# A change to a kernel

A Trainium2 kernel in raw Bass. Each change is traced through the code before it is run; then its result is given, and at the end why.

## The inputs

From the reference program:

~~~python
kernel_name = 'mk_xattn_ffn_d2_seqx_r4_3a98b7'
~~~

The reference program's inputs, by name, type and shape:

~~~text
x: float32 [4, 512, 512]
ctx_2048: float32 [4, 512, 512]
mask_BxS2_bk0: bool [4, 512]
L0_ffn_gate_w: float32 [1408, 512]
L0_ffn_up_w: float32 [1408, 512]
L0_ffn_down_w: float32 [512, 1408]
L0_ffn_gate_s: float32 [1408]
L0_ffn_up_s: float32 [1408]
L0_ffn_down_s: float32 [512]
L1_ffn_w_gate: float32 [2048, 512]
L1_ffn_w_up: float32 [2048, 512]
L1_ffn_w_down: float32 [512, 2048]
~~~

## The kernel

This version passes the check below. Parts that the changes do not touch are left out, as marked.

~~~python
import concourse.bass as bass
from concourse import mybir
from contextlib import ExitStack
T, D, B, S2 = 2048, 512, 4, 512
I0, I1 = 1408, 2048
P = 128
NT = T // P
TPB = NT // B
KD = D // P
C0, C1 = I0 // P, I1 // P
FP8_MAX, ACT_FLOOR, W_FLOOR = 448.0, 1e-4, 1e-6
Q_EPS, LN_EPS = 1e-5, 1e-5
# ... lines 13 to 15 left out
EXPONENT = 0x7F800000
# ... lines 17 to 19 left out
def fused_blocks(nc, x, ctx_t, ctx_n, mask, gate_t, up_t, down_t, gate_s, up_s, down_s,
                 wg_t, wu_t, wd_t, had512, had128, eye, half, out):
    fp32, bf16, fp16 = mybir.dt.float32, mybir.dt.bfloat16, mybir.dt.float16
    i32, u8 = mybir.dt.int32, mybir.dt.uint8
    ALU = mybir.AluOpType
    ACT = mybir.ActivationFunctionType
    AX = mybir.AxisListType
    RMAX, RADD = bass.bass_isa.ReduceOp.max, bass.bass_isa.ReduceOp.add
    with ExitStack() as ctx:
        def sb(name, shape, dt=fp32):
            return ctx.enter_context(nc.sbuf_tensor(name, shape, dt))
        def sem(name):
            return ctx.enter_context(nc.semaphore(name))
        X = sb("X", [P, NT, D])
        H512 = sb("H512", [P, KD, D], fp16)
        H128 = sb("H128", [P, P])
# ... lines 36 to 46 stand in the diff
        one_bf = sb("one_bf", [1, P], bf16)
        one_f = sb("one_f", [1, P])
        mbias = sb("mbias", [1, B * S2], bf16)
        vrow = sb("vrow", [1, B])
        valid = sb("valid", [P, B])
        wabs = sb("wabs", [P, 3, NT])
        wsum = sb("wsum", [P, 3])
        wtot = sb("wtot", [P, 3])
        wscale = sb("wscale", [P, 3])
        thr = sb("thr", [P, 3])
        nthr = sb("nthr", [P, 3])
        cmx = sb("cmx", [P, B, 16])
        cmxa = sb("cmxa", [P, B, 16])
        csafe = sb("csafe", [P, B, 16])
        cinv = sb("cinv", [P, B, 16])
        csd = sb("csd", [P, B, 16])
        KB = 256
        arena = sb("arena", [P, 161 * KB])
        def cut(kb, words, dt=fp32):
            a = arena[:, int(kb * KB):int(kb * KB) + words]
            return a if dt == fp32 else a.bitcast(dt)
        gW = cut(0, 2816, fp16).rearrange("p (k i) -> p k i", k=KD)
        uW = cut(11, 2816, fp16).rearrange("p (k i) -> p k i", k=KD)
# ... lines 70 to 96 stand in the diff
        W1 = cut(34, 12 * 1024, bf16).rearrange("p (n w) -> p n w", n=12)
        ctxs = cut(96, 16384).rearrange("p (e t k m) -> p e t k m", e=B, t=2, k=KD)
        c_xn = [cut(2 * u, 512) for u in range(2)]
        c_xT = [cut(4 + 2 * u, 512).rearrange("p (k m) -> p k m", k=KD) for u in range(2)]
        c_p = [cut(8 + 2 * u, 512) for u in range(2)]
        c_pT = [cut(12 + 2 * u, 512).rearrange("p (k m) -> p k m", k=KD) for u in range(2)]
        HA = [cut(82 + 8 * u, 2048) for u in range(2)]
        HB = cut(98, 2048)
        HC = [cut(106 + 8 * u, 2048) for u in range(2)]
# ... lines 106 to 117 left out
        a_sm = sb("a_sm", [P, 2, 5, KD])
# ... lines 119 to 122 left out
        def bank(i):
            return ps[:, i, :]
        def bank4(i):
            return ps[:, i, :].rearrange("p (k m) -> p k m", k=4)
        x_in = [sem(f"x_in{e}") for e in range(B)]
        cT_in, const_in, row_in, had_in = [sem(f"cT_in{e}") for e in range(B)], sem("const_in"), sem("row_in"), sem("had_in")
        w0_in, c_round, c_pround = sem("w0_in"), sem("c_round"), sem("c_pool_round")
        w1a_in = [sem("w1a_in0"), sem("w1a_in1")]
        w1a_done = sem("w1a_done")
        w1_in = [sem("w1_in0"), sem("w1_in1")]
        w1_mark, w1_done = sem("w1_mark"), sem("w1_done")
        prep, prep0, wdq_r, eye16 = sem("prep"), sem("prep0"), sem("wdq_ready"), sem("eye16")
        bc_ps, bc_sb = sem("bc_ps"), sem("bc_sb")
        c_amax, c_all, c_step = sem("c_amax"), sem("c_all"), sem("c_step")
        st_step, st_rstd = {}, {}
        for g in "abcd":
            st_step[g], st_rstd[g] = sem(g + "_stat"), sem(g + "_rstd")
        a_xn_r, a_smalls, a_v_r, a_round, a_xdq_r, a_tp, a_xT_r, a_mm, a_add = (
            sem("a_" + n) for n in ("xn_ready", "smalls", "v_ready", "rounding", "xdq_ready", "transposed", "xT_ready", "product", "added"))
        b_xn_r, b_tp, b_xh_r, b_xl_r, b_gu, b_sil_r, b_h_r, b_hh_r, b_hl_r, b_dn, b_scaled, b_add = (
            sem("b_" + n) for n in ("xn_ready", "transposed", "xh_ready", "xl_ready", "gate_up", "silu", "hidden", "hid_hi", "hid_lo", "down", "scaled", "added"))
        ctx2_in = sem("ctx2_in")
# ... lines 145 to 154 left out
        def tile_of(t, j):
            return t[:, bass.ds(j, 1), :].rearrange("p a d -> p (a d)")
        def wait(eng, s, v):
            if not isinstance(v, int) or v > 0:
                eng.wait_ge(s, v)
        def tiles(eng, body, lead, lag):
            first = lag + 2 + lag % 2
            end = NT - lead - (NT - lead) % 2
            for k in range(-lead, first):
                body(k, k % 2)
            with eng.Fori(first // 2, end // 2) as pair:
                for u in range(2):
                    body(2 * pair + u, u)
            for k in range(end, NT + lag):
                body(k, k % 2)
        def blocks(t, e):
            return t[:, e, :, :].rearrange("p k (n m) -> p (k n) m", m=P)
        def flat(t, e):
            return t[:, e, :, :].rearrange("p k m -> p (k m)")
        def spread(t, e):
            return t[:, e, :].unsqueeze(2).to_broadcast([P, 16, P])
        def on(j):
            return not isinstance(j, int) or 0 <= j < NT
        block = ctx.enter_context(nc.Block())
        w1_src = [w.rearrange("(k p) i -> p k i", p=P) for w in (wg_t, wu_t)] + [wd_t.rearrange("(c p) n -> p c n", p=P)]
        def w1_chunk(n):
            if n < 8:
                return w1_src[n // 4][:, n % 4, :]
# ... lines 183 to 198 stand in the diff
                for i in range(2):
# ... lines 200 to 222 stand in the diff
            sp.wait_ge(out_done, 16 * B)
# ... lines 224 to 261 stand in the diff
                if s == 0:
                    pool.wait_ge(d_h_r, 4 * j + 4)
# ... lines 264 to 267 left out
                a, b = (t.rearrange("p (a t w) -> p a t w", t=2, w=P << s) for t in (src, dst))
                nc.gpsimd.tensor_tensor(b[:, :, 1, :], a[:, :, 0, :], a[:, :, 1, :], ALU.subtract).then_inc(d_bfs, 1)
# ... lines 270 to 277 left out
            tiles(pool, d_body, 2, 1)
        def bf_bank(i):
            return ps[:, i, :].bitcast(bf16).rearrange("p (c m) -> p c m", c=8)
        qT_bank = ps[:, 4, 0:256].bitcast(bf16).rearrange("p (k m) -> p k m", k=KD)
        def used(c, n):
# ... lines 283 to 321 stand in the diff
                    wait(act, b_h_r, used(c, n))
# ... lines 323 to 340 stand in the diff
                    act.wait_ge(c_tp, k + 2)
                    wait(act, c_sc, k)
                    nc.scalar.activation(c_xT[w], bank4(w), ACT.Copy).then_inc(c_xT_r, 1)
                if on(k - 1):
                    act.wait_ge(c_ptp, k)
                    wait(act, c_ro, k - 2)
                    nc.scalar.activation(c_pT[w], bank4(4 + w), ACT.Copy).then_inc(c_pT_r, 1)
                if on(k):
                    act.wait_ge(c_neg, 2 * k + 2)
                    wait(act, c_ptp, k - 1)
                    wait(act, c_norm, 2 * k - 2)
# ... lines 352 to 358 stand in the diff
                act.wait_ge(d_gu, i + 1)
                wait(act, d_h_r, i - 1)
                nc.scalar.activation(d_sil[n % 2], bank(2 * (n % 2)), ACT.Silu, scale=f_sm[:, u, 4:5]).then_inc(d_sil_r, 1)
            def d_body(k, u):
                w = 1 - u
                front, mid, back, out_part = on(k + 1), on(k), on(k - 2), on(k - 3)
# ... lines 365 to 402 left out
                if back:
# ... lines 404 to 406 left out
                    for i in range(2):
                        nc.scalar.activation(yr[:, 1024 * i:1024 * i + 1024], Y[:, 1024 * i:1024 * i + 1024], ACT.Copy,
                                             bias=ROUND_INT, scale=y_sm[:, u, 7:8]).then_inc(d_yr, 1)
            act.wait_ge(c_add, NT)
            tiles(act, d_body, 1, 3)
        @block.vector
# ... lines 413 to 436 stand in the diff
                V.reciprocal(cinv[:, e, :], csafe[:, e, :]).then_inc(c_step, 1)
# ... lines 438 to 461 stand in the diff
                V.tensor_reduce(a, a_xn[u].rearrange("p (b m) -> p b m", m=P), AX.X, ALU.max,
                                apply_absolute_value=True).then_inc(a_smalls, 1)
                dve.wait_ge(a_smalls, n + 1)
                V.tensor_scalar(safe, a, ACT_FLOOR, None, ALU.max).then_inc(a_smalls, 1)
                dve.wait_ge(a_smalls, n + 2)
                V.reciprocal(inv, safe).then_inc(a_smalls, 1)
# ... lines 468 to 475 stand in the diff
                dve.wait_ge(a_round, n + 1)
                V.tensor_scalar(a_grid, a_pow, E4M3_LEAST, ROUND_E4M3, ALU.max, ALU.mult).then_inc(a_round, 1)
                dve.wait_ge(a_round, n + 2)
                V.tensor_tensor(a_t, a_v[u], a_grid, ALU.add).then_inc(a_round, 1)
# ... lines 480 to 531 stand in the diff
                    wait(dve, b_dn, 4 * g)
                V.tensor_tensor(hl[:, c, :], b_h[c % 2], hh[:, c, :], ALU.subtract).then_inc(b_hl_r, 1)
            def round_weights(n, u, i):
                dve.wait_ge(w1_in[u], (n - u) * 8 + 16)
                wait(dve, w1_done, n - 1)
                V.tensor_scalar(b_mark[u], w1raw[u], nthr[:, bass.ds(i, 1)], None, ALU.is_lt).then_inc(w1_mark, 1)
# ... lines 538 to 544 stand in the diff
                    wait(dve, b_hl_r, used(c, n))
                    V.scalar_tensor_tensor(b_h[c % 2], bank(2 * (c % 2) + 1), us[:, c:c + 1], b_sil[c % 2],
# ... lines 547 to 581 stand in the diff
                    stats("c", k + 2, u)
                if on(k - 1):
# ... lines 584 to 587 left out
                    dve.wait_ge(c_norm, 2 * k - 1)
                    V.tensor_tensor(c_sm[:, w, 4:5], c_sm[:, w, 3:4], valid[:, bass.ds(e, 1)], ALU.mult).then_inc(c_norm, 1)
# ... lines 590 to 595 stand in the diff
                    V.tensor_reduce(c_sm[:, u, 0:1], bank(2 + u), AX.X, ALU.max, negate=True).then_inc(c_neg, 1)
                    dve.wait_ge(c_neg, 2 * k + 1)
                    V.tensor_scalar(c_sm[:, u, 1:2], c_sm[:, u, 0:1], SM_SCALE, None, ALU.mult).then_inc(c_neg, 1)
                if on(k - 1):
                    dve.wait_ge(c_norm, 2 * k)
                    dve.wait_ge(c_ro, k)
# ... lines 602 to 608 stand in the diff
                dve.wait_ge(d_sil_r, i + 1)
# ... lines 610 to 612 left out
                V.scalar_tensor_tensor(HA[u][:, D * n:D * n + D], bank(2 * (n % 2) + 1), f_sm[:, u, 5:6], d_sil[n % 2],
                                       ALU.mult, ALU.mult).then_inc(d_h_r, 1)
            def butterfly(j, u, s):
                src, dst = (HA[u], HB, HA[u], HB)[s], (HB, HA[u], HB, HC[u])[s]
# ... lines 617 to 701 left out
            dve.wait_ge(c_add, NT)
            tiles(dve, d_body, 2, 3)
        @block.tensor
        def _(pe):
            M = nc.tensor.matmul
            def transposes(dst, src, eye_sb, done):
# ... lines 708 to 732 stand in the diff
                    for i, W in enumerate((gW, uW)):
                        for b in range(KD):
                            for part in (xhT, xlT):
# ... lines 736 to 766 stand in the diff
                    pe.wait_ge(c_xn_r, k + 2)
                    wait(pe, c_xT_r, k)
                    transposes(bank4(w), c_xn[w], I32[:, :], c_tp)
                if on(k - 1):
                    pe.wait_ge(c_p_r, k)
                    wait(pe, c_pT_r, k - 2)
                    transposes(bank4(4 + w), c_p[w], I32[:, :], c_ptp)
                if on(k):
# ... lines 775 to 779 left out
                    for b in range(KD):
                        last = M(bank(2 + u), c_xT[u][:, b, :],
# ... lines 782 to 802 left out
            def d_body(k, u):
# ... lines 804 to 835 left out
                if front:
                    pe.wait_ge(d_xl_r, k + 2)
                    wait(pe, d_add, k - 2)
                    for b in range(KD):
                        for part in (d_xh, d_xl):
                            last = M(bank(5), part[:, b, :], H512[:, b, :],
# ... lines 842 to 845 left out
                if back:
                    for n in range(4):
# ... lines 848 to 850 left out
                        for b in range(4):
                            last = M(bank(6 + n % 2)[:, b * P:b * P + P], hT[:, 4 * n + b, :], H128[:, :], start=True, stop=True)
                        last.then_inc(d_y, 1)
                if front:
                    pe.wait_ge(d_q_r, k + 2)
# ... lines 856 to 861 stand in the diff
            tiles(pe, d_body, 1, 3)
# ... lines 863 to 895 left out
~~~

## The check

Each version is built for the chip and then run in the instruction-level simulator with its race detector on. The run must end, and the outputs must be finite and agree with the reference within bounds. A version can fail by a data race, a semaphore race, a deadlock, NaN or inf, wrong values, a read of memory that it has not written, or a refusal by the build. The simulator fills memory that was never written with NaN and refuses most reads of bytes that still belong to an earlier tile. The race detector takes semaphore waits and drains, with what follows from them, as order. Queue order serves between TensorE's matmuls and transposes, except in the row-tile case below; on another engine it does not order a compute instruction's write after an earlier compute instruction's read, whatever the distance. It also counts as data races, when nothing orders them, two engines on one PSUM bank and 32-partition quadrant, reads included; two matmuls from different row tiles of one tiling mode into one bank and quadrant; and two Pool instructions in which different Q7 cores both read or both write the same 16 partitions, the cores being counted from each operand's start partition. A wait on an engine's compute instruction covers its earlier compute instructions. Most reads of SBUF or PSUM bytes last written under another tensor's name are refused, padding included.

## Change 1, to the kernel above

~~~diff
--- before.py
+++ after.py
@@ -36,11 +36,11 @@
         I32 = sb("I32", [P, P])
         I16 = sb("I16", [P, P], bf16)
         mhalf = sb("mhalf", [P, 1])
-        bn = sb("bn", [P, 2, 6])
-        mv = sb("mv", [P, 2, 2])
-        carrier = sb("carrier", [P, 2])
-        ve = sb("ve", [P, 2, 1])
-        rstd = sb("rstd", [P, 2, 1])
+        bn, mv, carrier, ve, rstd = {}, {}, {}, {}, {}
+        for r in ("a", "b"):
+            bn[r], mv[r], carrier[r] = sb("bn_" + r, [P, 2, 6]), sb("mv_" + r, [P, 2, 2]), sb("carrier_" + r, [P, 2])
+            ve[r], rstd[r] = sb("ve_" + r, [P, 2, 1]), sb("rstd_" + r, [P, 2, 1])
+        room = {"a": "a", "b": "b", "c": "a", "d": "b"}
         gs = sb("gs", [P, C0])
         us = sb("us", [P, C0])
         ds_bc = sb("ds_bc", [P, D])
@@ -70,27 +70,27 @@
         dW = cut(22, 2816, fp16).rearrange("p (c n) -> p c n", c=C0)
         mrow = cut(156, 512).bitcast(u8)[0:1, :]
         ds_row = cut(158, 512)[0:1, :]
-        ctxT = cut(34, 8192).rearrange("p (e k m) -> p e k m", e=B, k=KD)
-        wdq = cut(66, 8192).rearrange("p (e k m) -> p e k m", e=B, k=KD)
-        a_xn = [cut(106 + 2 * u, 512) for u in range(2)]
-        a_v = [cut(110 + 2 * u, 512) for u in range(2)]
-        a_pow = cut(114, 512)
-        a_grid = cut(116, 512)
-        a_t = cut(118, 512)
-        a_q = [cut(120 + 2 * u, 512) for u in range(2)]
-        a_xdq = [cut(124 + 2 * u, 512) for u in range(2)]
-        a_xT = [cut(128 + 2 * u, 512).rearrange("p (k m) -> p k m", k=KD) for u in range(2)]
-        w1a = [cut(132 + 6 * u, 1536).rearrange("p (w m) -> p w m", w=3) for u in range(2)]
-        hh = cut(82, 2816, fp16).rearrange("p (c m) -> p c m", c=C0)
-        hl = cut(93, 2816, fp16).rearrange("p (c m) -> p c m", c=C0)
-        xhT = cut(104, 1024, fp16).rearrange("p (k m) -> p k m", k=KD)
-        xlT = cut(108, 1024, fp16).rearrange("p (k m) -> p k m", k=KD)
-        b_xn = [cut(112 + 2 * t, 512) for t in range(4)]
-        b_sil = [cut(120 + 2 * u, 512) for u in range(2)]
-        b_h = [cut(124 + 2 * u, 512) for u in range(2)]
-        b_tmp = [cut(128 + 2 * u, 512) for u in range(2)]
-        b_mark = [cut(132 + 4 * u, 1024, bf16) for u in range(2)]
-        w1raw = [cut(144 + 8 * u, 2048) for u in range(2)]
+        ctxT = cut(96, 4096).rearrange("p (e k m) -> p e k m", e=2, k=KD)
+        wdq = cut(112, 4096).rearrange("p (e k m) -> p e k m", e=2, k=KD)
+        a_xn = [cut(128 + 2 * u, 512) for u in range(2)]
+        a_v = [cut(132 + 2 * u, 512) for u in range(2)]
+        a_pow = cut(136, 512)
+        a_grid = cut(138, 512)
+        a_t = cut(140, 512)
+        a_q = [cut(142 + 2 * u, 512) for u in range(2)]
+        a_xdq = [cut(146 + 2 * u, 512) for u in range(2)]
+        a_xT = [cut(150 + 2 * u, 512).rearrange("p (k m) -> p k m", k=KD) for u in range(2)]
+        w1a = [cut(84 + 6 * u, 1536).rearrange("p (w m) -> p w m", w=3) for u in range(2)]
+        hh = cut(34, 2816, fp16).rearrange("p (c m) -> p c m", c=C0)
+        hl = cut(45, 2816, fp16).rearrange("p (c m) -> p c m", c=C0)
+        xhT = cut(56, 1024, fp16).rearrange("p (k m) -> p k m", k=KD)
+        xlT = cut(60, 1024, fp16).rearrange("p (k m) -> p k m", k=KD)
+        b_xn = [cut(64 + 2 * t, 512) for t in range(4)]
+        b_sil = [cut(72 + 2 * u, 512) for u in range(2)]
+        b_h = [cut(76 + 2 * u, 512) for u in range(2)]
+        b_tmp = [cut(80 + 2 * u, 512) for u in range(2)]
+        b_mark = [cut(16 + 4 * u, 1024, bf16) for u in range(2)]
+        w1raw = [cut(24, 2048), cut(84, 2048)]
         Wg = cut(34, 4096, bf16).rearrange("p (k i) -> p k i", k=KD)
         Wu = cut(50, 4096, bf16).rearrange("p (k i) -> p k i", k=KD)
         Wd = cut(66, 4096, bf16).rearrange("p (c n) -> p c n", c=C1)
@@ -183,16 +183,25 @@
             return w1_src[2][:, 4 * (n - 8):4 * (n - 8) + 4, :]
         @block.sync
         def _(sp):
-            for e in range(B):
-                sp.dma_start(ctxT[:, e, :, :], ctx_t[e].rearrange("(k p) m -> p k m", p=P)).then_inc(cT_in[e], 16)
+            for dst, src in ((I32[:, :], eye), (mhalf[:, :], half)):
+                sp.dma_start(dst, src).then_inc(const_in, 16)
+            for dst, src in ((gs[:, :], gate_s), (us[:, :], up_s), (ds_row[:, :], down_s), (cut(156, 512).bitcast(i32)[0:1, :], mask)):
+                sp.dma_start(dst, src).then_inc(row_in, 16)
+            def ctx_load(e):
+                if e >= 2:
+                    sp.wait_ge(wdq_r, e - 1)
+                sp.dma_start(ctxT[:, e % 2, :, :], ctx_t[e].rearrange("(k p) m -> p k m", p=P)).then_inc(cT_in[e], 16)
+            def x_load(e):
                 sp.dma_start(X[:, TPB * e:TPB * e + TPB, :], x_v[:, TPB * e:TPB * e + TPB, :]).then_inc(x_in[e], 16)
-                if e == 0:
-                    for dst, src in ((I32[:, :], eye), (mhalf[:, :], half)):
-                        sp.dma_start(dst, src).then_inc(const_in, 16)
+            ctx_load(0)
+            x_load(0)
+            sp.wait_ge(w0_in, 48)
+            ctx_load(1)
+            x_load(1)
             for dst, src in ((H128[:, :], had128), (H512[:, :, :], had512.rearrange("(k p) m -> p k m", p=P))):
                 sp.dma_start(dst, src).then_inc(had_in, 16)
-            for dst, src in ((gs[:, :], gate_s), (us[:, :], up_s), (ds_row[:, :], down_s), (cut(156, 512).bitcast(i32)[0:1, :], mask)):
-                sp.dma_start(dst, src).then_inc(row_in, 16)
+            x_load(2)
+            x_load(3)
             def w1a_load(k):
                 if k >= 2:
                     sp.wait_ge(w1a_done, 3 * (k - 1))
@@ -200,23 +209,23 @@
                     sp.dma_start(w1a[k % 2][:, i, :], w1_src[i][:, k // 4, D * (k % 4):D * (k % 4) + D]).then_inc(w1a_in[k % 2], 16)
                 sp.dma_start(w1a[k % 2][:, 2, :], w1_src[2][:, k, :]).then_inc(w1a_in[k % 2], 16)
             for k in range(NT):
+                if k == 2:
+                    ctx_load(2)
+                elif k == 6:
+                    ctx_load(3)
                 w1a_load(k)
+            sp.wait_ge(prep0, 4)
+            sp.wait_ge(bc_sb, 2)
             sp.wait_ge(a_add, NT)
-            sp.wait_ge(bc_sb, 2)
+            for e in range(B):
+                for t, src in enumerate((ctx_t, ctx_n)):
+                    sp.dma_start(ctxs[:, B - 1 - e, t, :, :], src[e].rearrange("(k p) m -> p k m", p=P)).then_inc(ctx2_in, 16)
+            sp.wait_ge(w1a_done, 3 * NT)
+            sp.wait_ge(b_add, NT)
             for n in range(12):
                 if n >= 2:
                     sp.wait_ge(w1_done, n - 1)
-                elif n == 0:
-                    sp.wait_ge(w1a_done, 3 * NT)
                 sp.dma_start(w1raw[n % 2], w1_chunk(n)).then_inc(w1_in[n % 2], 16)
-            sp.wait_ge(w1_done, 12)
-            for e in range(B):
-                if e == 1:
-                    sp.wait_ge(b_add, NT)
-                if e:
-                    sp.wait_ge(ctx2_in, 32 * e)
-                for t, src in enumerate((ctx_t, ctx_n)):
-                    sp.dma_start(ctxs[:, B - 1 - e, t, :, :], src[e].rearrange("(k p) m -> p k m", p=P)).then_inc(ctx2_in, 16)
             for j in range(0, NT, TPB):
                 sp.wait_ge(d_add, j + TPB)
                 sp.dma_start(out_v[:, j:j + TPB, :], X[:, j:j + TPB, :]).then_inc(out_done, 16)
@@ -224,38 +233,54 @@
         @block.gpsimd
         def _(pool):
             def root(g, j, u):
+                r = room[g]
                 pool.wait_ge(st_step[g], 4 * j + 4)
-                nc.gpsimd.tensor_tensor(rstd[:, u, :], ve[:, u, :], mhalf[:, :], ALU.pow).then_inc(st_rstd[g], 1)
+                nc.gpsimd.tensor_tensor(rstd[r][:, u, :], ve[r][:, u, :], mhalf[:, :], ALU.pow).then_inc(st_rstd[g], 1)
             def maxima(e):
                 pool.wait_ge(c_amax, e + 1)
                 nc.gpsimd.partition_all_reduce(cmxa[:, e, :], cmx[:, e, :], P, RMAX).then_inc(c_all, 1)
             def context_rounding(e, step):
-                n = 3 * (e - 1)
-                if step == 0:
-                    pool.wait_ge(wdq_r, e)
-                    pool.wait_ge(c_step, 7 * e + 7)
-                    nc.gpsimd.tensor_tensor(flat(wdq, e), flat(wdq, e), flat(ctxT, e), ALU.add).then_inc(c_pround, 1)
-                elif step == 1:
-                    pool.wait_ge(c_pround, 2 * e - 1)
-                    nc.gpsimd.tensor_tensor(flat(wdq, e), flat(wdq, e), flat(ctxT, e), ALU.subtract).then_inc(c_pround, 1)
-                else:
-                    pool.wait_ge(c_pround, 2 * e)
-                    nc.gpsimd.tensor_tensor(blocks(wdq, e), blocks(wdq, e), spread(csd, e), ALU.mult).then_inc(wdq_r, 1)
+                n = 8 * (e - 1)
+                w, grid = wdq[:, e % 2, :, :], ctxT[:, e % 2, :, :]
+                for b in range(KD):
+                    if step == 0:
+                        pool.wait_ge(c_step, 7 * e + 7)
+                        nc.gpsimd.tensor_tensor(w[:, b, :], w[:, b, :], grid[:, b, :], ALU.add).then_inc(c_pround, 1)
+                    elif step == 1:
+                        pool.wait_ge(c_pround, n + b + 1)
+                        nc.gpsimd.tensor_tensor(w[:, b, :], w[:, b, :], grid[:, b, :], ALU.subtract).then_inc(c_pround, 1)
+                    else:
+                        pool.wait_ge(c_pround, n + 4 + b + 1)
+                        part = w[:, b, :].rearrange("p (n m) -> p n m", m=P)
+                        last = nc.gpsimd.tensor_tensor(part, part, spread(csd, e)[:, 4 * b:4 * b + 4, :], ALU.mult)
+                if step == 2:
+                    last.then_inc(wdq_r, 1)
             pool.wait_ge(const_in, 32)
             maxima(0)
-            for j in range(NT):
-                if 3 <= j < B + 2:
-                    maxima(j - 2)
-                root("a", j, j % 2)
-                if j == 3:
-                    for dst, src in ((gW, gate_t.rearrange("(k p) i -> p k i", p=P)), (uW, up_t.rearrange("(k p) i -> p k i", p=P)),
-                                     (dW, down_t.rearrange("(c p) n -> p c n", p=P))):
-                        pool.dma_start(dst, src).then_inc(w0_in, 16)
-                if 3 <= j < 12:
-                    context_rounding((j - 3) // 3 + 1, (j - 3) % 3)
+            root("a", 0, 0)
+            for dst, src in ((gW, gate_t.rearrange("(k p) i -> p k i", p=P)), (uW, up_t.rearrange("(k p) i -> p k i", p=P)),
+                             (dW, down_t.rearrange("(c p) n -> p c n", p=P))):
+                pool.dma_start(dst, src).then_inc(w0_in, 16)
+            for t in range(1, 4):
+                root("a", t, t % 2)
+            for t in range(4):
+                root("b", t, t % 2)
+            for g in range(3):
+                e, j = g + 1, 4 * g + 4
+                if g == 0:
+                    maxima(1)
+                for t in range(4):
+                    root("a", j + t, t % 2)
+                    if t < 3:
+                        context_rounding(e, t)
+                root("b", j, 0)
+                root("b", j + 1, 1)
+                if e + 1 < B:
+                    maxima(e + 1)
+                root("b", j + 2, 0)
+                root("b", j + 3, 1)
             pool.wait_ge(prep, 1)
             nc.gpsimd.partition_all_reduce(wtot[:, :], wsum[:, :], P, RADD).then_inc(prep, 1)
-            tiles(pool, lambda k, u: on(k) and root("b", k, u), 0, 0)
             tiles(pool, lambda k, u: on(k) and root("c", k, u), 0, 0)
             def butterfly(j, u, s):
                 src, dst = (HA[u], HB, HA[u], HB)[s], (HB, HA[u], HB, HC[u])[s]
@@ -283,39 +308,44 @@
             return n - 1 if c >= 2 else (n, n - 2)[c]
         @block.scalar
         def _(act):
-            def a_body(k, u):
-                if on(k + 1):
-                    w = 1 - u
-                    act.wait_ge(a_smalls, 5 * (k + 1) + 5)
-                    wait(act, a_round, 4 * k)
-                    for b in range(KD):
-                        nc.scalar.activation(a_v[w][:, b * P:b * P + P], a_xn[w][:, b * P:b * P + P], ACT.Copy,
-                                             scale=a_sm[:, w, 3, b:b + 1]).then_inc(a_v_r, 1)
-                if on(k):
-                    act.wait_ge(a_round, 4 * k + 4)
-                    wait(act, a_tp, k - 1)
-                    for b in range(KD):
-                        nc.scalar.activation(a_xdq[u][:, b * P:b * P + P], a_q[u][:, b * P:b * P + P], ACT.Copy,
-                                             scale=a_sm[:, u, 4, b:b + 1]).then_inc(a_xdq_r, 1)
-                    act.wait_ge(a_tp, k + 1)
-                    wait(act, a_mm, k - 1)
-                    nc.scalar.activation(a_xT[u], bank4(u), ACT.Copy).then_inc(a_xT_r, 1)
-                    act.wait_ge(w1a_in[u], 48 * (k // 2) + 48 if isinstance(k, int) else 24 * (k - u) + 48)
-                    for i in range(3):
-                        nc.scalar.activation(w1a[u][:, i, :], w1a[u][:, i, :], ACT.Abs,
-                                             accum_out=wabs[:, i, bass.ds(k, 1)]).then_inc(w1a_done, 1)
-            tiles(act, a_body, 1, 0)
-            def b_evac(g, t):
-                act.wait_ge(b_tp, 4 * g + t + 1)
+            def a_scale(j):
+                u = j % 2
+                act.wait_ge(a_smalls, 5 * j + 5)
+                wait(act, a_round, 4 * j - 4)
+                for b in range(KD):
+                    nc.scalar.activation(a_v[u][:, b * P:b * P + P], a_xn[u][:, b * P:b * P + P], ACT.Copy,
+                                         scale=a_sm[:, u, 3, b:b + 1]).then_inc(a_v_r, 1)
+            def a_back(j):
+                u = j % 2
+                act.wait_ge(a_round, 4 * j + 4)
+                wait(act, a_tp, j - 1)
+                for b in range(KD):
+                    nc.scalar.activation(a_xdq[u][:, b * P:b * P + P], a_q[u][:, b * P:b * P + P], ACT.Copy,
+                                         scale=a_sm[:, u, 4, b:b + 1]).then_inc(a_xdq_r, 1)
+            def a_evac(j):
+                act.wait_ge(a_tp, j + 1)
+                wait(act, a_mm, j - 1)
+                nc.scalar.activation(a_xT[j % 2], bank4(4), ACT.Copy).then_inc(a_xT_r, 1)
+            def weight_sums(k):
+                if k >= NT:
+                    return
+                act.wait_ge(w1a_in[k % 2], 48 * (k // 2) + 48)
+                for i in range(3):
+                    nc.scalar.activation(w1a[k % 2][:, i, :], w1a[k % 2][:, i, :], ACT.Abs,
+                                         accum_out=wabs[:, i, k:k + 1]).then_inc(w1a_done, 1)
+            def b_evac(j):
+                t = j % 4
+                act.wait_ge(b_tp, j + 1)
                 if t == 0:
-                    wait(act, b_gu, C0 * g)
-                nc.scalar.activation(xhT[:, :, t * P:t * P + P], bank4(4 + t % 2), ACT.Copy).then_inc(b_xh_r, 1)
+                    wait(act, b_gu, C0 * (j // 4))
+                nc.scalar.activation(xhT[:, :, t * P:t * P + P], bank4(t), ACT.Copy).then_inc(b_xh_r, 1)
             def b_high(g, c):
                 act.wait_ge(b_h_r, C0 * g + c + 1)
                 if c == 0:
                     wait(act, b_dn, 4 * g)
                 nc.scalar.activation(hh[:, c, :], b_h[c % 2], ACT.Copy).then_inc(b_hh_r, 1)
-            def b_group(g, last):
+            def b_group(g):
+                j, more = 4 * g + 4, g + 1 < B
                 for c in range(C0):
                     n = C0 * g + c
                     act.wait_ge(b_gu, n + 1)
@@ -323,18 +353,44 @@
                     nc.scalar.activation(b_sil[c % 2], bank(2 * (c % 2)), ACT.Silu, scale=gs[:, c:c + 1]).then_inc(b_sil_r, 1)
                     if c >= 1:
                         b_high(g, c - 1)
+                    if more:
+                        if c in (0, 1, 3):
+                            weight_sums(6 * g + (0, 1, 3).index(c))
+                        if c in (2, 4, 6, 8):
+                            a_scale(j + c // 2 - 1)
+                        if c in (5, 7, 9):
+                            a_back(j + (c - 5) // 2)
+                        if c in (6, 8, 10):
+                            a_evac(j + (c - 6) // 2)
                 b_high(g, C0 - 1)
-                if not last:
-                    for t in range(4):
-                        b_evac(g + 1, t)
-            act.wait_ge(a_add, NT)
+                if more:
+                    a_back(j + 3)
+                    weight_sums(6 * g + 3)
+                    a_evac(j + 3)
+                    weight_sums(6 * g + 4)
+                    b_evac(j)
+                    b_evac(j + 1)
+                    weight_sums(6 * g + 5)
+                    b_evac(j + 2)
+                    b_evac(j + 3)
+            a_scale(0)
+            a_back(0)
+            a_evac(0)
+            a_scale(1)
+            a_back(1)
+            a_evac(1)
+            a_scale(2)
+            a_back(2)
+            a_evac(2)
+            a_scale(3)
+            a_back(3)
+            b_evac(0)
+            a_evac(3)
+            for t in range(1, 4):
+                b_evac(t)
             act.wait_ge(row_in, 64)
-            for t in range(4):
-                b_evac(0, t)
-            b_group(0, False)
-            with act.Fori(1, 3) as g:
-                b_group(g, False)
-            b_group(3, True)
+            for g in range(B):
+                b_group(g)
             def c_body(k, u):
                 w = 1 - u
                 if on(k + 1):
@@ -352,7 +408,6 @@
                     nc.scalar.activation(c_p[u], bank(2 + u), ACT.Exp, bias=c_sm[:, u, 1:2], scale=SM_SCALE,
                                          accum_out=c_sm[:, u, 2:3]).then_inc(c_p_r, 1)
             act.wait_ge(b_add, NT)
-            act.wait_ge(w1_done, 12)
             tiles(act, c_body, 1, 1)
             def d_silu(k, u, n):
                 i = 4 * k + n
@@ -413,24 +468,24 @@
         def _(dve):
             V = nc.vector
             def stats(g, j, u):
-                s = st_step[g]
+                s, r = st_step[g], room[g]
                 wait(dve, s, 4 * j - 4)
                 wait(dve, st_rstd[g], j - 1)
-                V.bn_stats(bn[:, u, :], tile_of(X, j)).then_inc(s, 1)
+                V.bn_stats(bn[r][:, u, :], tile_of(X, j)).then_inc(s, 1)
                 dve.wait_ge(s, 4 * j + 1)
-                V.memset(carrier[:, u:u + 1], 0.0).then_inc(s, 1)
-                V.bn_aggr(mv[:, u, :], bn[:, u, :]).then_inc(s, 1)
+                V.memset(carrier[r][:, u:u + 1], 0.0).then_inc(s, 1)
+                V.bn_aggr(mv[r][:, u, :], bn[r][:, u, :]).then_inc(s, 1)
                 dve.wait_ge(s, 4 * j + 3)
-                V.tensor_scalar(ve[:, u, :], mv[:, u, 1:2], LN_EPS, None, ALU.add).then_inc(s, 1)
+                V.tensor_scalar(ve[r][:, u, :], mv[r][:, u, 1:2], LN_EPS, None, ALU.add).then_inc(s, 1)
             def norm(g, j, u, dst, ready):
+                r = room[g]
                 dve.wait_ge(st_rstd[g], j + 1)
-                V.tensor_scalar(dst, tile_of(X, j), mv[:, u, 0:1], rstd[:, u, :], ALU.subtract, ALU.mult).then_inc(ready, 1)
-            dve.wait_ge(const_in, 32)
-            V.tensor_copy(I16[:, :], I32[:, :]).then_inc(eye16, 1)
+                V.tensor_scalar(dst, tile_of(X, j), mv[r][:, u, 0:1], rstd[r][:, u, :], ALU.subtract, ALU.mult).then_inc(ready, 1)
+            def context_max(e):
+                dve.wait_ge(cT_in[e], 16)
+                V.tensor_reduce(cmx[:, e, :], blocks(ctxT, e % 2), AX.X, ALU.max, apply_absolute_value=True).then_inc(c_amax, 1)
             def context_scales(e):
                 n = 7 * e
-                dve.wait_ge(cT_in[e], 16)
-                V.tensor_reduce(cmx[:, e, :], blocks(ctxT, e), AX.X, ALU.max, apply_absolute_value=True).then_inc(c_amax, 1)
                 dve.wait_ge(c_all, e + 1)
                 V.tensor_scalar(csafe[:, e, :], cmxa[:, e, :], W_FLOOR, None, ALU.max).then_inc(c_step, 1)
                 dve.wait_ge(c_step, n + 1)
@@ -438,24 +493,34 @@
                 V.tensor_scalar(csd[:, e, :], csafe[:, e, :], 1.0 / FP8_MAX, None, ALU.mult).then_inc(c_step, 1)
                 dve.wait_ge(c_step, n + 3)
                 V.tensor_scalar(cinv[:, e, :], cinv[:, e, :], FP8_MAX, None, ALU.mult).then_inc(c_step, 1)
+            def context_scaled(e):
+                wait(dve, a_mm, 4 * e - 4)
+                dve.wait_ge(c_step, 7 * e + 4)
+                V.tensor_tensor(blocks(wdq, e % 2), blocks(ctxT, e % 2), spread(cinv, e), ALU.mult).then_inc(c_step, 1)
             def context_grid(e):
-                n = 7 * e + 4
+                n, grid = 7 * e + 5, flat(ctxT, e % 2)
                 dve.wait_ge(c_step, n)
-                V.tensor_tensor(blocks(wdq, e), blocks(ctxT, e), spread(cinv, e), ALU.mult).then_inc(c_step, 1)
+                V.tensor_scalar(grid.bitcast(i32), flat(wdq, e % 2).bitcast(i32), EXPONENT, None, ALU.bitwise_and).then_inc(c_step, 1)
                 dve.wait_ge(c_step, n + 1)
-                grid = flat(ctxT, e)
-                V.tensor_scalar(grid.bitcast(i32), flat(wdq, e).bitcast(i32), EXPONENT, None, ALU.bitwise_and).then_inc(c_step, 1)
-                dve.wait_ge(c_step, n + 2)
                 V.tensor_scalar(grid, grid, E4M3_LEAST, ROUND_E4M3, ALU.max, ALU.mult).then_inc(c_step, 1)
-            context_scales(0)
-            context_grid(0)
-            dve.wait_ge(c_step, 7)
-            V.tensor_tensor(flat(wdq, 0), flat(wdq, 0), flat(ctxT, 0), ALU.add).then_inc(c_round, 1)
-            dve.wait_ge(c_round, 1)
-            V.tensor_tensor(flat(wdq, 0), flat(wdq, 0), flat(ctxT, 0), ALU.subtract).then_inc(c_round, 1)
-            dve.wait_ge(c_round, 2)
-            V.tensor_tensor(blocks(wdq, 0), blocks(wdq, 0), spread(csd, 0), ALU.mult).then_inc(wdq_r, 1)
-            def a_scales(j, u):
+            def first_rounding(step):
+                if step == 0:
+                    dve.wait_ge(c_step, 7)
+                    V.tensor_tensor(flat(wdq, 0), flat(wdq, 0), flat(ctxT, 0), ALU.add).then_inc(c_round, 1)
+                elif step == 1:
+                    dve.wait_ge(c_round, 1)
+                    V.tensor_tensor(flat(wdq, 0), flat(wdq, 0), flat(ctxT, 0), ALU.subtract).then_inc(c_round, 1)
+                else:
+                    dve.wait_ge(c_round, 2)
+                    V.tensor_tensor(blocks(wdq, 0), blocks(wdq, 0), spread(csd, 0), ALU.mult).then_inc(wdq_r, 1)
+            def a_stats(j):
+                dve.wait_ge(x_in[j // 4], 16)
+                stats("a", j, j % 2)
+            def a_norm(j):
+                u = j % 2
+                wait(dve, a_v_r, 4 * j - 4)
+                wait(dve, a_xdq_r, 4 * j - 4)
+                norm("a", j, u, a_xn[u], a_xn_r)
                 n = 5 * j
                 a, safe, inv, to8, back = (a_sm[:, u, i, :] for i in range(5))
                 dve.wait_ge(a_xn_r, j + 1)
@@ -468,8 +533,8 @@
                 V.tensor_scalar(back, safe, 1.0 / FP8_MAX, None, ALU.mult).then_inc(a_smalls, 1)
                 dve.wait_ge(a_smalls, n + 4)
                 V.tensor_scalar(to8, inv, FP8_MAX, None, ALU.mult).then_inc(a_smalls, 1)
-            def a_rounding(j, u):
-                n = 4 * j
+            def a_rounding(j):
+                u, n = j % 2, 4 * j
                 dve.wait_ge(a_v_r, 4 * j + 4)
                 wait(dve, a_round, n)
                 V.tensor_scalar(a_pow.bitcast(i32), a_v[u].bitcast(i32), EXPONENT, None, ALU.bitwise_and).then_inc(a_round, 1)
@@ -480,52 +545,73 @@
                 dve.wait_ge(a_round, n + 3)
                 wait(dve, a_xdq_r, 4 * j - 4)
                 V.tensor_tensor(a_q[u], a_t, a_grid, ALU.subtract).then_inc(a_round, 1)
-            def a_body(k, u):
-                w = 1 - u
-                if isinstance(k, int) and 1 <= k < B:
-                    context_scales(k)
-                    context_grid(k)
-                if isinstance(k, int) and 1 < k <= B:
-                    dve.wait_ge(x_in[k - 1], 16)
-                if on(k + 2):
-                    stats("a", k + 2, u)
-                if on(k):
-                    a_rounding(k, u)
-                if on(k + 1):
-                    wait(dve, a_v_r, 4 * k)
-                    wait(dve, a_xdq_r, 4 * k)
-                    norm("a", k + 1, w, a_xn[w], a_xn_r)
-                    a_scales(k + 1, w)
-                if on(k - 2):
-                    dve.wait_ge(a_mm, k - 1)
-                    V.tensor_tensor(tile_of(X, k - 2), tile_of(X, k - 2), bank(2 + u), ALU.add).then_inc(a_add, 1)
-            dve.wait_ge(x_in[0], 16)
-            tiles(dve, a_body, 2, 2)
+            def a_residual(j):
+                dve.wait_ge(a_mm, j + 1)
+                V.tensor_tensor(tile_of(X, j), tile_of(X, j), bank(5), ALU.add).then_inc(a_add, 1)
+            def b_stats(j):
+                dve.wait_ge(a_add, j + 1)
+                stats("b", j, j % 2)
+            def b_norm(j):
+                wait(dve, b_tp, j - 3)
+                norm("b", j, j % 2, b_xn[j % 4], b_xn_r)
+            def b_low(j):
+                t = j % 4
+                dve.wait_ge(b_xh_r, j + 1)
+                V.tensor_tensor(xlT[:, :, t * P:t * P + P], bank4(t), xhT[:, :, t * P:t * P + P],
+                                ALU.subtract).then_inc(b_xl_r, 1)
             V.memset(one_f[:, :], 1.0).then_inc(prep0, 1)
             V.memset(one_bf[:, :], 1.0).then_inc(prep0, 1)
+            dve.wait_ge(const_in, 32)
+            V.tensor_copy(I16[:, :], I32[:, :]).then_inc(eye16, 1)
             dve.wait_ge(row_in, 64)
             V.tensor_reduce(vrow[:, :], mrow[:, :].rearrange("p (e m) -> p e m", e=B), AX.X, ALU.max).then_inc(prep0, 1)
             V.tensor_scalar(mbias[:, :], mrow[:, :], 1.0, -MASKED, ALU.subtract, ALU.mult).then_inc(prep0, 1)
             dve.wait_ge(bc_ps, 1)
             V.tensor_copy(ds_bc[:, :], bank(7)).then_inc(bc_sb, 1)
             V.tensor_copy(valid[:, :], bank(6)[:, 0:B]).then_inc(bc_sb, 1)
-            dve.wait_ge(w1a_done, 3 * NT)
-            V.tensor_reduce(wsum[:, :], wabs[:, :, :], AX.X, ALU.add).then_inc(prep, 1)
-            dve.wait_ge(prep, 2)
-            V.tensor_scalar(wscale[:, :], wtot[:, :], 1.0 / (D * I1), Q_EPS, ALU.mult, ALU.max).then_inc(prep, 1)
-            dve.wait_ge(prep, 3)
-            V.tensor_scalar(thr[:, :], wscale[:, :], 0.5, None, ALU.mult).then_inc(prep, 1)
-            V.tensor_scalar(nthr[:, :], wscale[:, :], -0.5, None, ALU.mult).then_inc(prep, 1)
-            def b_stats(g, t):
-                stats("b", 4 * g + t, t % 2)
-            def b_norm(g, t):
-                wait(dve, b_tp, 4 * g + t - 3)
-                norm("b", 4 * g + t, t % 2, b_xn[t], b_xn_r)
-            def b_low(g, t):
-                j = 4 * g + t
-                dve.wait_ge(b_xh_r, j + 1)
-                V.tensor_tensor(xlT[:, :, t * P:t * P + P], bank4(4 + t % 2), xhT[:, :, t * P:t * P + P],
-                                ALU.subtract).then_inc(b_xl_r, 1)
+            context_max(0)
+            a_stats(0)
+            context_scales(0)
+            a_norm(0)
+            context_scaled(0)
+            context_grid(0)
+            a_stats(1)
+            first_rounding(0)
+            a_rounding(0)
+            first_rounding(1)
+            a_norm(1)
+            first_rounding(2)
+            a_stats(2)
+            a_rounding(1)
+            a_norm(2)
+            a_stats(3)
+            a_rounding(2)
+            a_residual(0)
+            a_norm(3)
+            b_stats(0)
+            a_rounding(3)
+            b_norm(0)
+            a_residual(1)
+            b_stats(1)
+            b_norm(1)
+            a_residual(2)
+            b_stats(2)
+            b_norm(2)
+            b_low(0)
+            a_residual(3)
+            b_stats(3)
+            b_low(1)
+            b_norm(3)
+            b_low(2)
+            b_low(3)
+            def weight_scales():
+                dve.wait_ge(w1a_done, 3 * NT)
+                V.tensor_reduce(wsum[:, :], wabs[:, :, :], AX.X, ALU.add).then_inc(prep, 1)
+                dve.wait_ge(prep, 2)
+                V.tensor_scalar(wscale[:, :], wtot[:, :], 1.0 / (D * I1), Q_EPS, ALU.mult, ALU.max).then_inc(prep, 1)
+                dve.wait_ge(prep, 3)
+                V.tensor_scalar(thr[:, :], wscale[:, :], 0.5, None, ALU.mult).then_inc(prep, 1)
+                V.tensor_scalar(nthr[:, :], wscale[:, :], -0.5, None, ALU.mult).then_inc(prep, 1)
             def h_low(g, c):
                 dve.wait_ge(b_hh_r, C0 * g + c + 1)
                 if c == 0:
@@ -538,7 +624,18 @@
                 dve.wait_ge(w1_mark, n + 1)
                 V.scalar_tensor_tensor(W1[:, bass.ds(n, 1), :].rearrange("p a w -> p (a w)"), w1raw[u], thr[:, bass.ds(i, 1)],
                                        b_mark[u], ALU.is_gt, ALU.subtract).then_inc(w1_done, 1)
-            def b_group(g, last):
+            def b_down(j):
+                t = j % 4
+                dve.wait_ge(b_dn, j + 1)
+                wait(dve, b_add, j - 1)
+                V.tensor_tensor(b_tmp[t % 2], bank(6 + t % 2), ds_bc[:, :], ALU.mult).then_inc(b_scaled, 1)
+                dve.wait_ge(b_scaled, j + 1)
+                V.tensor_tensor(tile_of(X, j), tile_of(X, j), b_tmp[t % 2], ALU.add).then_inc(b_add, 1)
+            def b_group(g):
+                j, more = 4 * g + 4, g + 1 < B
+                if g == 0:
+                    context_max(1)
+                    context_scales(1)
                 for c in range(C0):
                     n = C0 * g + c
                     dve.wait_ge(b_sil_r, n + 1)
@@ -547,35 +644,56 @@
                                            ALU.mult, ALU.mult).then_inc(b_h_r, 1)
                     if c >= 1:
                         h_low(g, c - 1)
-                    if not last:
+                    if more:
+                        if c in (4, 6, 8, 10):
+                            a_rounding(j + (c - 4) // 2)
+                        if c in (8, 10):
+                            a_residual(j + (c - 8) // 2)
+                        if c in (0, 2, 4, 6):
+                            a_stats(j + c // 2)
                         if c in (1, 3, 5, 7):
-                            b_stats(g + 1, c // 2)
-                        if c in (2, 4, 6, 8):
-                            b_norm(g + 1, c // 2 - 1)
-                            round_weights(4 * g + c // 2 - 1, (c // 2 - 1) % 2, g)
+                            a_norm(j + c // 2)
+                        if c == 9:
+                            b_stats(j)
+                            b_norm(j)
+                        if g == 0 and c == 0:
+                            context_scaled(1)
+                        if g == 0 and c == 1:
+                            context_grid(1)
+                    elif c == 2:
+                        weight_scales()
                 h_low(g, C0 - 1)
-                if not last:
+                if more:
+                    e = g + 2
+                    b_stats(j + 1)
+                    if e < B:
+                        context_max(e)
+                    b_norm(j + 1)
+                    b_down(j - 4)
+                    if e < B:
+                        context_scales(e)
+                    a_residual(j + 2)
+                    b_stats(j + 2)
+                    if e < B:
+                        context_scaled(e)
+                    b_norm(j + 2)
+                    b_down(j - 3)
+                    if e < B:
+                        context_grid(e)
+                    a_residual(j + 3)
+                    b_stats(j + 3)
+                    b_low(j)
+                    b_low(j + 1)
+                    b_norm(j + 3)
+                    b_down(j - 2)
+                    b_low(j + 2)
+                    b_low(j + 3)
+                    b_down(j - 1)
+                else:
                     for t in range(4):
-                        b_low(g + 1, t)
-                for t in range(4):
-                    j = 4 * g + t
-                    dve.wait_ge(b_dn, j + 1)
-                    wait(dve, b_add, j - 1)
-                    V.tensor_tensor(b_tmp[t % 2], bank(6 + t % 2), ds_bc[:, :], ALU.mult).then_inc(b_scaled, 1)
-                    dve.wait_ge(b_scaled, j + 1)
-                    V.tensor_tensor(tile_of(X, j), tile_of(X, j), b_tmp[t % 2], ALU.add).then_inc(b_add, 1)
-            dve.wait_ge(a_add, NT)
-            dve.wait_ge(bc_sb, 2)
-            dve.wait_ge(prep, 5)
-            for t in range(4):
-                b_stats(0, t)
-                b_norm(0, t)
-            for t in range(4):
-                b_low(0, t)
-            b_group(0, False)
-            with dve.Fori(1, 3) as g:
-                b_group(g, False)
-            b_group(3, True)
+                        b_down(j - 4 + t)
+            for g in range(B):
+                b_group(g)
             def c_body(k, u):
                 w = 1 - u
                 if on(k + 2):
@@ -590,6 +708,8 @@
                 if on(k + 2):
                     wait(dve, c_tp, k + 1)
                     norm("c", k + 2, u, c_xn[u], c_xn_r)
+                if not isinstance(k, int) or 2 <= k < 14:
+                    round_weights(k - 2, u, (k - 2) // 4)
                 if on(k):
                     dve.wait_ge(c_sc, k + 1)
                     wait(dve, c_p_r, k - 1)
@@ -602,7 +722,7 @@
                     V.scalar_tensor_tensor(tile_of(X, k - 1), bank(6 + w), c_sm[:, w, 4:5], tile_of(X, k - 1),
                                            ALU.mult, ALU.add).then_inc(c_add, 1)
             dve.wait_ge(b_add, NT)
-            dve.wait_ge(w1_done, 12)
+            dve.wait_ge(prep, 5)
             tiles(dve, c_body, 2, 1)
             def d_hidden(k, u, n):
                 i = 4 * k + n
@@ -708,25 +828,35 @@
                 for b in range(KD):
                     last = nc.tensor.transpose(dst[:, b, :], src[:, b * P:b * P + P], eye_sb)
                 last.then_inc(done, 1)
-            def a_body(k, u):
-                pe.wait_ge(a_xdq_r, 4 * k + 4)
-                wait(pe, a_xT_r, k - 1)
-                transposes(bank4(u), a_xdq[u], I32[:, :], a_tp)
-                pe.wait_ge(a_xT_r, k + 1)
-                wait(pe, a_add, k - 1)
-                pe.wait_ge(wdq_r, k // 4 + 1)
+            def a_turn(j):
+                pe.wait_ge(a_xdq_r, 4 * j + 4)
+                wait(pe, a_xT_r, j)
+                transposes(bank4(4), a_xdq[j % 2], I32[:, :], a_tp)
+            def a_product(j):
+                e, u = j // 4, j % 2
+                pe.wait_ge(a_xT_r, j + 1)
+                wait(pe, a_add, j)
+                pe.wait_ge(wdq_r, e + 1)
                 for b in range(KD):
-                    last = M(bank(2 + u), a_xT[u][:, b, :],
-                             wdq[:, bass.ds(k // 4, 1), b, :].rearrange("p a m -> p (a m)"), start=(b == 0), stop=(b == KD - 1))
+                    last = M(bank(5), a_xT[u][:, b, :], wdq[:, e % 2, b, :], start=(b == 0), stop=(b == KD - 1))
                 last.then_inc(a_mm, 1)
-            pe.wait_ge(const_in, 32)
-            tiles(pe, a_body, 0, 0)
-            def b_transpose(g, t):
-                j = 4 * g + t
+            def b_turn(j):
+                g, t = j // 4, j % 4
                 pe.wait_ge(b_xn_r, j + 1)
-                wait(pe, b_xl_r, j - 1)
-                transposes(bank4(4 + t % 2), b_xn[t], I32[:, :], b_tp)
-            def b_group(g, last_group):
+                wait(pe, b_h_r, C0 * g)
+                transposes(bank4(t), b_xn[t], I32[:, :], b_tp)
+            def b_down(j):
+                g, t = j // 4, j % 4
+                wait(pe, b_scaled, j - 1)
+                for c in range(C0):
+                    if t == 0:
+                        pe.wait_ge(b_hl_r, C0 * g + c + 1)
+                    for part in (hh, hl):
+                        last = M(bank(6 + t % 2), part[:, c, t * P:t * P + P], dW[:, c, :],
+                                 start=(c == 0 and part is hh), stop=(c == C0 - 1 and part is hl))
+                last.then_inc(b_dn, 1)
+            def b_group(g):
+                j, more = 4 * g + 4, g + 1 < B
                 pe.wait_ge(b_xl_r, 4 * g + 4)
                 for c in range(C0):
                     wait(pe, b_h_r, used(c, C0 * g + c))
@@ -736,31 +866,42 @@
                                 last = M(bank(2 * (c % 2) + i), W[:, b, c * P:c * P + P], part[:, b, :],
                                          start=(b == 0 and part is xhT), stop=(b == KD - 1 and part is xlT))
                     last.then_inc(b_gu, 1)
-                if not last_group:
-                    for t in range(4):
-                        b_transpose(g + 1, t)
-                for t in range(4):
-                    wait(pe, b_scaled, 4 * g + t - 1)
-                    for c in range(C0):
-                        if t == 0:
-                            pe.wait_ge(b_hl_r, C0 * g + c + 1)
-                        for part in (hh, hl):
-                            last = M(bank(6 + t % 2), part[:, c, t * P:t * P + P], dW[:, c, :],
-                                     start=(c == 0 and part is hh), stop=(c == C0 - 1 and part is hl))
-                    last.then_inc(b_dn, 1)
+                    if more:
+                        if c in (6, 8, 10):
+                            a_turn(j + (c - 6) // 2)
+                        if c in (7, 9):
+                            a_product(j + (c - 7) // 2)
+                b_down(j - 4)
+                if more:
+                    a_product(j + 2)
+                    a_turn(j + 3)
+                b_down(j - 3)
+                if more:
+                    a_product(j + 3)
+                    b_turn(j)
+                    b_turn(j + 1)
+                b_down(j - 2)
+                if more:
+                    b_turn(j + 2)
+                    b_turn(j + 3)
+                b_down(j - 1)
             pe.wait_ge(prep0, 4)
             pe.wait_ge(row_in, 64)
             M(bank(7), one_f[:, :], ds_row[:, :], start=True, stop=True)
             M(bank(6)[:, 0:B], one_f[:, :], vrow[:, :], start=True, stop=True).then_inc(bc_ps, 1)
-            pe.wait_ge(a_add, NT)
+            pe.wait_ge(const_in, 32)
+            for t in range(3):
+                a_turn(t)
+                a_product(t)
+            b_turn(0)
+            a_turn(3)
+            a_product(3)
+            for t in range(1, 4):
+                b_turn(t)
             pe.wait_ge(w0_in, 48)
             pe.wait_ge(bc_sb, 2)
-            for t in range(4):
-                b_transpose(0, t)
-            b_group(0, False)
-            with pe.Fori(1, 3) as g:
-                b_group(g, False)
-            b_group(3, True)
+            for g in range(B):
+                b_group(g)
             def c_body(k, u):
                 w = 1 - u
                 if on(k + 1):
@@ -856,6 +997,7 @@
                     transposes(qT_bank, d_q, I16[:, :], d_qtp)
                 if mid:
                     gate_up(k, u, 3)
+            pe.wait_ge(w1_done, 12)
             pe.wait_ge(had_in, 32)
             pe.wait_ge(eye16, 1)
             pe.wait_ge(c_add, NT)
~~~

### Trace

1. Hunks in order.
   - Statistics scratch becomes two rooms: `room` sends a and c to "a", b and d to "b".
   - Arena map: ctxT 96-112, wdq 112-128 (two slots each), a buffers 128-154, w1a 84-96, b buffers 34-84, b_mark 16-24, w1raw 24-32 and 84-92.
   - SP: new load order. The ctx2 loads move ahead of the w1 loads and lose `sp.wait_ge(ctx2_in, 32 * e)`.
   - Pool: roots a and b interleaved; context rounding is split by k.
   - Act, DVE, PE: phase a of group g+1 is woven into `b_group(g)`, with bank 4 for a transposes, 5 for a products, 0-3 for b transposes.
   - `round_weights` moves into DVE's `c_body`. The waits on `w1_done` leave Act and DVE; PE gains one before d.

2. Arena overlaps. hh 34-45, hl 45-56, xhT 56-60, xlT 60-64, b_xn 64-72, b_sil 72-76, b_h 76-80, b_tmp 80-84, w1a 84-96, ctxT from 96: disjoint. a_xT ends at 154, mrow is 156-158, ds_row 158-160. Scratch grows by under 200 bytes per partition; the total cannot be formed from the printed lines.

3. Do the rooms collide? bn_aggr of b tile 2 overwrites the mv slot read by `norm` of b tile 0. In between, `stats("b", 1, 1)` waits b_stat >= 5, an increment issued after that norm, so it covers the read. For a, `a_norm` waits a_xn_r >= j+1 at once. Pool's rstd write waits st_step >= 4j+4, behind norm j-2. Phase c takes over room a only after b_add NT. Ordered.

4. The prologue. SP waits w0_in 48; Pool issues those DMAs after root a0, which needs only const_in, rows, ctx 0 and x 0, all issued earlier. DVE residual(0) needs product(0) and wdq_r 1, from `first_rounding(2)`, earlier on DVE. PE product(1) needs a_add 1, and DVE reaches it after rounding(2), which needs Act's a_scale(2) behind a_evac(1); PE's turn(1) precedes product(1). Act's b_evac(0) precedes a_evac(3), and PE issues b_turn(0) before a_turn(3). No cycle.

5. Group 0, j=4, weave.
   - DVE norm(4) at c=1, Act scale(4) c=2, DVE rounding(4) c=4, Act back(4) c=5, PE turn(4) c=6, Act evac(4) c=6, PE product(4) c=7, DVE residual(4) c=8.
   - Act a_scale(6) at c=6 waits a_round 20, from DVE rounding(5) at c=6. That needs silu 6 and b_high(5), both issued by Act before the scale.
   - DVE norm(7) at c=7 waits a_xdq_r 24, from Act back(5) at c=7, which needs rounding(5). Met.
   - product(4) needs wdq_r 2: Pool's step 2 comes after root a6, whose statistics are DVE c=4. Met.

6. Group 0 tail. PE: down(0), product(6), turn(7), down(1), product(7), turns b4, b5, down(2), b6, b7, down(3). DVE down(0) precedes residual(6), which feeds product(7). DVE b_low(4), b_low(5) need Act evacuations after b turns 4 and 5, both ahead of down(2). b_norm(7) precedes DVE down(2). down(3) waits b_scaled 2, from DVE down(0) and down(1). Pool's maxima(2) follows root b5, matching DVE's context_max(2), b_norm(5), scales(2). No cycle.

7. PSUM. b_turn writes banks 0-3 after b_h_r reaches 11g; b_low waits b_xh_r, so Act and DVE do not share a bank; gate-up waits b_xl_r 4g+4. Bank 4 is reused behind a_xT_r, bank 5 behind a_add, banks 6 and 7 behind b_scaled, after bc_sb 2. Each pair has its wait.

8. Context slots. wdq slot 0 for e=2 is rewritten after a_mm 4; ctx_load(2) waits wdq_r 1, ctx_load(3) wdq_r 2. Pool counts: e=1 adds make 1-4, subtracts 5-8; step 1 waits b+1, step 2 waits 5+b. Only the last multiply increments wdq_r, and a wait on it covers the earlier ones. `spread(csd, e)[:, 4 * b:4 * b + 4, :]` and `part` are both [128, 4, 128].

9. Weights. weight_sums covers 0-5, 6-11, 12-15, giving w1a_done 48. SP's ctx_load(3) at k=6 needs wdq_r 2, reached in group 0. round_weights runs for k=2..13, n=0..11: static 2 and 3, looped 4..13. w1_in is per slot: n=0 waits 16, n=2 waits 32. W1 (34-82) is written after b_add NT. Act's d writes follow c_add NT, which covers round_weights; PE waits w1_done 12 before d.

10. Now ctx2. Old SP: `if e: sp.wait_ge(ctx2_in, 32 * e)`, so at most one pair was in flight and every count 32(e+1) meant exactly pairs 0..e. New SP issues eight DMAs, `.then_inc(ctx2_in, 16)` each, with nothing between. Are the destination bytes free? Regions 96-160 are behind a_add NT, prep0 4 and bc_sb 2, so yes.

11. Is the count still meaningful? The Trainium skill's DMA page says DMAs finish independently on up to 16 engines, that completion is not FIFO per issuing engine, and that DMAs in flight sharing one semaphore can meet a wait for the earlier one with the later one's increments. A waiter for 32 could now be met by 16 from pair 0 and 16 from pair 2. Only a waiter for 128 would be safe.

12. Which value does the consumer use? The first c users of ctxs sit in PE's left-out lines (775-779 or 782-802), and the diff alters none of them. Printed evidence: the old pairs were loaded one at a time, with the first, slot 3, let go before b_add; that serialisation serves only waiters that take pairs separately, with value 32(e+1). Elsewhere this code gives each separately waited load its own semaphore (`cT_in[e]`, `x_in[e]`, `w1_in[u]`) and waits shared ones for their full total (48, 64, 32). ctx2_in was the one shared stream, kept legal by the removed chain.

13. Could another wait restore it? After the ctx loads SP waits w1a_done and b_add, neither of which follows ctx2_in. The w1 DMAs on the same queue come later, and nothing printed puts a wait for them ahead of PE's first use of ctxs. Nothing printed closes it.

14. Weighing. The weave, banks, rooms and weights all close. The remaining fault is the removed chain on ctx2_in: PE's partial wait in phase c is likely to be satisfiable by different increments. It would be reported as a semaphore race, ahead of any data race on ctxs. The uncertainty is the left-out wait value; a full 128 would let the version pass. Forecast: a semaphore race on ctx2_in.

Verdict before the run: it fails with a semaphore race (chance of passing: 33 in 100).

### Result

The version failed with a semaphore race.

~~~text
SemaphoreRace: PE (I-5604) waits for semaphore $159 ctx2_in >= 32, which can be met by SP (I-136) (incremented it to 16), SP (I-137) (incremented it to 32) and also by SP (I-142) (incremented it to 112), SP (I-143) (incremented it to 128): on hardware the wait may pass after either.
~~~

## Trying a fix

Steps 10 to 12 found this fault. SP (I-136) and SP (I-137) are the first pair, worth 32; SP (I-142) and SP (I-143) are the last, reaching 128 unordered. PE (I-5604) likely takes one pair. The repair can order each pair behind its predecessors' completion.

~~~diff
--- before.py
+++ after.py
@@ -219,4 +219,6 @@
             sp.wait_ge(a_add, NT)
             for e in range(B):
+                if e:
+                    sp.wait_ge(ctx2_in, 32 * e)
                 for t, src in enumerate((ctx_t, ctx_n)):
                     sp.dma_start(ctxs[:, B - 1 - e, t, :, :], src[e].rearrange("(k p) m -> p k m", p=P)).then_inc(ctx2_in, 16)
~~~

Pair e now starts only after all 32 * e earlier increments, so its own increments come after those a partial wait counts. The waits at 32, 64 and 96 need only DMAs already issued, so they add no cycle, and no count or space total changes. The loads keep their new early place, before the w1 loads. What remains is a second fault behind this one, in the woven groups or in left-out lines. Chance of passing: 87 in 100.

The patched version passed the check.

The pass confirms that chaining the pairs closes the race, and no second fault showed; the patched version was not run on a chip. It cures the fault. Given up is the overlap between pairs of ctx2 loads; their early place stays. One semaphore per pair, as `cT_in[e]` has, would keep that overlap, but needs changes to PE waits in left-out lines. Of those waits the message shows only the one for 32; the values of the later ones stay inferred.

## Why change 1 failed

By the Trainium skill's DMA page, DMAs from one issuing queue need not complete in order, and a wait on a semaphore shared by DMAs in flight can be filled by a later DMA's increments. Before the change, SP's wait for 32e kept pair e unissued until every earlier pair had landed.

A chip would be exposed as well: the same page reports stale partitions read on trn2 in a test program with this pattern. That this kernel would read stale ctxs was not run; the loads are issued well before phase c, so it may be rare.

The trace in hindsight. Steps 10 and 11 decided it. Step 11's example, "16 from pair 0 and 16 from pair 2", is one mixture that the missing order allows; the message names the last pair instead. Step 12 inferred a wait of 32(e+1) from the old chain; the message settles the first such value, a PE wait at 32, and with it step 14's doubt that the wait might be for the full 128. The patched version keeps the weave, rooms and arena map unchanged, which supports the conclusions of steps 2 to 9 as far as this check goes.

One detail of step 5 is false: a_round reaches 20 at the end of DVE's rounding(4) at c=4, since rounding(j) ends at 4j + 4, so `a_scale(6)` does not wait for rounding(5) at c=6. The wait is met earlier than the step says, and its conclusion stands. Step 12 also overstates its contrast: each `w1_in[u]` is shared by six loads that are waited for separately, and the waits on `w1_done` keep those counts legal, so ctx2_in was not the only shared stream. The same holds for each `w1a_in` semaphore, whose waits take three loads at a time behind `w1a_done`. Step 1 says too broadly that the waits on `w1_done` leave DVE: the wait for 12 before phase c goes, but `wait(dve, w1_done, n - 1)` stays in `round_weights`.

To carry over. When a change removes a wait between DMAs that increment one semaphore, check every consumer's wait value. A value still identifies which DMAs landed only where each increment that it does not count is ordered after the wait, or after the increments that it counts.
